# A change to a kernel

A Trainium2 kernel in raw Bass for eight cores. Each change is traced through the code before it is run; then its result is given, and at the end why.

## The inputs

From the reference program:

~~~python
kernel_name = 'mk_seq_preln_d1_jaxref_1024_773b11'
def setup_inputs(seed: int = 0):
    np.random.seed(seed)
    _w = jnp.asarray
    def _L0_attn_setup():
        import jax, jax.numpy as jnp
        import numpy as np
        key = jax.random.key(seed)
        ks = jax.random.split(key, 5)
        B, T, D = (4, 4096, 1024)
        x = jax.random.normal(ks[0], (B, T, D), dtype=jnp.float32)
        Wqkv = jax.random.normal(ks[1], (D, 3 * D), dtype=jnp.float32) * D ** (-0.5)
        bqkv = jax.random.normal(ks[2], (3 * D,), dtype=jnp.float32) * 0.02
        Wout = jax.random.normal(ks[3], (D, D), dtype=jnp.float32) * D ** (-0.5)
        bout = jax.random.normal(ks[4], (D,), dtype=jnp.float32) * 0.02
        return {'x': x, 'Wqkv': Wqkv, 'bqkv': bqkv, 'Wout': Wout, 'bout': bout}
    _L0_attn_in = _L0_attn_setup()
    def _L0_ffn_setup():
        import jax, jax.numpy as jnp
        import numpy as np
        LN_EPS = 1e-05
        def layer_norm(x, g, b):
            mu = jnp.mean(x, axis=-1, keepdims=True)
            var = jnp.mean(jnp.square(x - mu), axis=-1, keepdims=True)
            return (x - mu) * jax.lax.rsqrt(var + LN_EPS) * g + b
        def ternary_quant(w):
            scale = 1.0 / jnp.clip(jnp.mean(jnp.abs(w)), 1e-05)
            wq = jnp.clip(jnp.round(w * scale), -1.0, 1.0) / scale
            return w + jax.lax.stop_gradient(wq - w)
        key = jax.random.key(seed)
        ks = jax.random.split(key, 3)
        dim, hidden = (1024, 4096)
        B, S = (8, 1024)
        x = jax.random.normal(ks[0], (B, S, dim), dtype=jnp.float32)
        w1 = jax.random.normal(ks[1], (hidden, dim), dtype=jnp.float32) * 0.02
        w2 = jax.random.normal(ks[2], (dim, hidden), dtype=jnp.float32) * 0.02
        return {'x': x, 'ln1_g': jnp.ones((dim,), jnp.float32), 'ln1_b': jnp.zeros((dim,), jnp.float32), 'w1': w1, 'b1': jnp.zeros((hidden,), jnp.float32), 'ln2_g': jnp.ones((hidden,), jnp.float32), 'ln2_b': jnp.zeros((hidden,), jnp.float32), 'w2': w2, 'b2': jnp.zeros((dim,), jnp.float32)}
    _L0_ffn_in = _L0_ffn_setup()
    _d = {
        "L0_attn_x": _L0_attn_in["x"],
        "L0_attn_Wqkv": _L0_attn_in["Wqkv"],
        "L0_attn_bqkv": _L0_attn_in["bqkv"],
        "L0_attn_Wout": _L0_attn_in["Wout"],
        "L0_attn_bout": _L0_attn_in["bout"],
        "L0_ffn_ln1_g": _L0_ffn_in["ln1_g"],
        "L0_ffn_ln1_b": _L0_ffn_in["ln1_b"],
        "L0_ffn_w1": _L0_ffn_in["w1"],
        "L0_ffn_b1": _L0_ffn_in["b1"],
        "L0_ffn_ln2_g": _L0_ffn_in["ln2_g"],
        "L0_ffn_ln2_b": _L0_ffn_in["ln2_b"],
        "L0_ffn_w2": _L0_ffn_in["w2"],
        "L0_ffn_b2": _L0_ffn_in["b2"],
    }
    _x0 = _d["L0_attn_x"]
    _d["L0_attn_x"] = jax.random.normal(jax.random.fold_in(jax.random.key(seed), 1), (8, 4096, 1024), dtype=_x0.dtype)
    del _x0
    return _d
~~~

## The kernel

This version passes the check below. Parts that the changes do not touch are left out, as marked.

~~~python
import numpy as np
import ml_dtypes
from contextlib import ExitStack
import concourse.bass as bass
import concourse.mybir as mybir
from concourse.bass_utils import run_bass_kernel_spmd
F32 = mybir.dt.float32
BF16 = mybir.dt.bfloat16
FP8 = mybir.dt.float8e4
I8 = mybir.dt.int8
AF = mybir.ActivationFunctionType
ALU = mybir.AluOpType
AX = mybir.AxisListType
D = 1024
H = 4096
E3 = 3 * D
EPS = 1e-5
C_BQ = 0
C_G1 = 8
C_B1L = 16
C_B1F = 24
C_G2 = 56
C_B2L = 88
N_COLS = 120
NQ1 = 20
NK = 4
class Sem:
    def __init__(self, nc, es, name):
        self.h = es.enter_context(nc.semaphore(name))
        self.name = name
        self.n = 0
    def inc(self, inst, k=1):
        inst.then_inc(self.h, k)
        self.n += k
        return inst
def build_program(T):
    NT = T // 128
    NG = NT // 4
    nc = bass.Bass("TRN2", target_bir_lowering=False)
    x_d = nc.dram_tensor("x", [T, D], F32, kind="ExternalInput").ap()
    wqkv_d = nc.dram_tensor("wqkv", [D, E3], F32, kind="ExternalInput").ap()
    wout_d = nc.dram_tensor("wout", [D, D], F32, kind="ExternalInput").ap()
    w1t_d = nc.dram_tensor("w1t", [D, H], F32, kind="ExternalInput").ap()
    w2t_d = nc.dram_tensor("w2t", [H, D], F32, kind="ExternalInput").ap()
    cols_d = nc.dram_tensor("cols", [128, N_COLS], F32, kind="ExternalInput").ap()
    bkv_d = nc.dram_tensor("bkv", [1, 2 * D], F32, kind="ExternalInput").ap()
    bout_d = nc.dram_tensor("bout", [1, D], F32, kind="ExternalInput").ap()
    b2_d = nc.dram_tensor("b2", [1, D], F32, kind="ExternalInput").ap()
    out_d = nc.dram_tensor("out", [T, D], F32, kind="ExternalOutput").ap()
    x2_d = nc.dram_tensor("x2scr", [T, D], F32, kind="Internal").ap()
    zs_d = nc.dram_tensor("zscr", [4 * 128, 8 * 512], BF16, kind="Internal").ap()
# ... lines 52 to 57 left out
    def sb(name, shape, dtype):
        return es.enter_context(nc.sbuf_tensor(name, shape, dtype))
    with nc.sbuf_tensor("z1T", [128, 8 * T], BF16) as z1T:
# ... lines 61 to 63 left out
    sb("pad_z23", [128, 2 * 8 * 512], BF16)
    t1w = sb("t1w", [128, 16 * 512], FP8)
    t2w = sb("t2w", [128, 16 * 512], FP8)
    t3w = sb("t3w", [128, 16 * 512], FP8)
    t4w = sb("t4w", [128, 16 * 512], FP8)
    identb = sb("identb", [128, 128], BF16)
    onesf = sb("onesf", [128, 128], F32)
# ... lines 71 to 81 left out
    def sbA(name, shape, dtype):
        return esA.enter_context(nc.sbuf_tensor(name, shape, dtype))
# ... lines 84 to 87 left out
    with nc.sbuf_tensor("kb4", [128, 4 * D], F32) as kb4:
# ... lines 89 to 93 left out
    with nc.sbuf_tensor("brow", [1, 2 * D], F32) as brow:
# ... lines 95 to 102 left out
    def sbB(name, shape, dtype):
        return esB.enter_context(nc.sbuf_tensor(name, shape, dtype))
    w1q = sbB("w1q", [128, 8 * H], FP8)
    w2q = sbB("w2q", [128, 32 * D], FP8)
    sbB("pad_wq", [128, 8 * D], BF16)
    wout = sbB("wout_sb", [128, 8 * D], BF16)
# ... lines 109 to 118 left out
    def sbC(name, shape, dtype):
        return esC.enter_context(nc.sbuf_tensor(name, shape, dtype))
# ... lines 121 to 136 left out
    tps = p1.enter_context(nc.psum_tensor("tps", [128, D], BF16))
    mis = p1.enter_context(nc.psum_tensor("mis", [128, 512], F32))
    kvps = [p1.enter_context(nc.psum_tensor(f"kvps{i}", [128, D], F32)) for i in range(3)]
    p1.close()
    p2 = ExitStack()
    q0ps = p2.enter_context(nc.psum_tensor("q0ps", [128, 512], F32))
    p2.enter_context(nc.psum_tensor("pad_mis2", [128, 512], F32))
    q1ps = p2.enter_context(nc.psum_tensor("q1ps", [128, 512], F32))
    zps = p2.enter_context(nc.psum_tensor("zps", [128, 1024], BF16))
    patt = [p2.enter_context(nc.psum_tensor(f"patt{i}", [128, D], F32)) for i in range(2)]
# ... lines 147 to 149 left out
    y1p0 = p3.enter_context(nc.psum_tensor("y1p0", [128, 512], F32))
    p3.enter_context(nc.psum_tensor("pad_mis3", [128, 512], F32))
    y1p1 = p3.enter_context(nc.psum_tensor("y1p1", [128, 512], F32))
    y2x = p3.enter_context(nc.psum_tensor("y2x", [128, 512], F32))
    y2p = [p3.enter_context(nc.psum_tensor(f"y2p{i}", [128, D], F32)) for i in range(2)]
    p3.close()
    y1p = [y1p0, y1p1]
    def S(name):
        return Sem(nc, es, name)
# ... lines 159 to 175 left out
    atm = S("atm"); xbd = S("xbd"); x2d = S("x2d"); rsd = S("rsd"); r2d = S("r2d"); z1d = S("z1d"); zpm = S("zpm")
    zev = S("zev"); q2d = S("q2d")
    y1d = S("y1d"); gld = S("gld"); sqd = S("sqd"); aqd = S("aqd"); h4d = S("h4d"); asd = S("asd")
    smm = S("smm"); vr2 = S("vr2"); sd2 = S("sd2"); y2d = S("y2d"); od = S("od")
    zst = [S(f"zst{i}") for i in range(4)]
    zld = [S(f"zld{i}") for i in range(4)]
    td = S("td"); ssd = S("ssd"); y2r = S("y2r")
    xb2 = S("xb2"); csm = S("csm"); rwd = S("rwd"); bcm = S("bcm"); cbd = S("cbd")
    wseq = [("m1", i) for i in range(32)] + [("m2", i) for i in range(18)]
# ... lines 185 to 188 left out
    NW = len(wseq)
# ... lines 190 to 197 left out
    STEP_M2 = wstep[m2_last] + 1
    assert wstep[q1_first] >= STEP_M1 + 3 and STEP_M2 + 1 < NT
    N1H = 2 * (32 - NQ1)
    NH = N1H + 2 * 32
    halves = [list(range(3 * t, min(3 * t + 3, NH))) for t in range(NT)]
    assert 3 * (NT - 2) >= NH
    def w1_src(i):
        c, qd = i // 4, i % 4
        return w1t_d[c * 128:(c + 1) * 128, qd * 1024:(qd + 1) * 1024]
    def w2_src(r):
        return w2t_d[r * 128:(r + 1) * 128, :]
    def w1_dst(i):
        c, qd = i // 4, i % 4
        return w1q[:, c * H + qd * 1024:c * H + (qd + 1) * 1024]
    def wslot(s):
        return wst[:, s * 1024:(s + 1) * 1024]
    def w2slot(h):
        return wst2[:, (h % 3) * 512:(h % 3 + 1) * 512]
    def half_src(h):
        if h < N1H:
            i, hh = NQ1 + h // 2, h % 2
            return w1_src(i)[:, hh * 512:(hh + 1) * 512]
        r, hh = (h - N1H) // 2, h % 2
        return w2_src(r)[:, hh * 512:(hh + 1) * 512]
    def half_dst(h):
        if h < N1H:
            i, hh = NQ1 + h // 2, h % 2
            return w1_dst(i)[:, hh * 512:(hh + 1) * 512]
        k = h - N1H
        return w2blk(k // 2, k % 2)
    def xslot(n):
        return xr[:, (n % 4) * D:(n % 4 + 1) * D]
    def x2slot(t):
        return x2r[:, (t % 4) * D:(t % 4 + 1) * D]
    def rows(dram, t):
        return dram[t * 128:(t + 1) * 128, :]
    def qblock(s, e, i):
        r, k = (e // 2, i) if s % 2 == 0 else (i, e // 2)
        o = r * 1024 + (e % 2) * 512 + k * 128
        return qT[:, o:o + 128]
    def qchunk(s, e):
        q4 = qT[:, :].rearrange("p (r k) -> p r k", r=4)
        if s % 2 == 0:
            return q4[:, e // 2, (e % 2) * 512:(e % 2 + 1) * 512]
        o = (e % 2) * 512 + (e // 2) * 128
        return q4[:, :, o:o + 128]
    def qpsum(s, e):
        if s == 0 and 2 <= e < 6:
            return patt[(e - 2) // 2][:, (e % 2) * 512:(e % 2 + 1) * 512]
        return qps[e % 2][:, :]
# ... lines 248 to 250 left out
    def kbuf(j):
        return kb4[:, j * D:(j + 1) * D] if j < NK else kb[:, :]
    def zslot(g):
        return g if g < 4 else 2 + g % 2
    def zgroup(slot):
        return z1T[:, slot * 4096:(slot + 1) * 4096]
    def ztile(n):
        zg = zgroup(n // 4).rearrange("p (c t) -> p c t", c=8)
        return zg[:, :, (n % 4) * 128:(n % 4 + 1) * 128]
    def zblock(n, c):
        o = (n // 4) * 4096 + c * 512 + (n % 4) * 128
        return z1T[:, o:o + 128]
    def zmoving(slot, c):
        return z1T[:, slot * 4096 + c * 512:slot * 4096 + (c + 1) * 512]
    def w2blk(r, hh):
        o = hh * 16384 + r * 512
        return w2q[:, o:o + 512]
    def hq(j, i):
        return h4T[:, :].rearrange("p (r t) -> p r t", r=32)[
            :, 16 * j:16 * j + 16, 256 * i:256 * i + 256]
    def s3d(st):
        return st[:, :].rearrange("p (r t) -> p r t", r=16)
    def left(p, r, u):
        o = u * 128
        if p in (1, 2):
            o += ((p - 1) * 16 + r) * 512
            return h4T[:, o:o + 128]
        if p in (4, 7):
            o += 256 + ((16 if p == 4 else 0) + r) * 512
            return h4T[:, o:o + 128]
        st = {3: s4t, 5: s1t, 6: s2t}[p]
        return st[:, r * 256 + o:r * 256 + o + 128]
    def right(p, r):
        if p == 1:
            return w2blk(r, 0)
        if p == 2:
            return w2blk(16 + r, 0)
        if p == 3:
            return w2blk(16 + r, 1)
        tw = {4: t4w, 5: t1w, 6: t2w, 7: t3w}[p]
        return tw[:, r * 512:(r + 1) * 512]
    def pbank(p, u):
        if p in (1, 6, 7):
            return y2p[0][:, u * 512:(u + 1) * 512]
        if p in (2, 5, 3):
            return y2p[1][:, u * 512:(u + 1) * 512]
        return y1p1[:, :] if u else y2x[:, :]
    pseq = [(p, u) for p in (1, 2, 4, 6, 5, 7, 3) for u in range(2)]
    reads = {(1, 0): [(0, 0)], (1, 1): [(1, 0)], (2, 0): [(0, 0)], (2, 1): [(1, 0)],
# ... lines 300 to 302 left out
    def y2_done(g):
        return 0 if g < 0 else 4 + 14 * g
    def rd_of(g, p, u):
        return 14 * (g - 1) + pseq.index((p, u)) + 1
    def out_order(g):
        return [4 * g + i for i in ((0, 1, 2, 3) if g == 0 else (2, 3, 0, 1))]
    stores = [t for g in range(NG) for t in out_order(g)]
    with es, nc.Block() as block:
        @block.sync
        def _(sy):
            def load_x(n):
                xl[n % 4].inc(sy.dma_start(out=xslot(n), in_=rows(x_d, n % NT)), 16)
            def store_z(g):
                sy.wait_ge(zev.h, 4 * g + 4)
                zst[g - 4].inc(sy.dma_start(out=zs_d[(g - 4) * 128:(g - 3) * 128, :],
                                            in_=zgroup(g)), 16)
            load_x(0)
# ... lines 320 to 329 left out
            for t in range(NT - 4):
                sy.wait_ge(x2s[t % 4].h, 16 * (t // 4 + 1))
                sy.wait_ge(z1d.h, t + 1)
                load_x(NT + t + 4)
                if t % 4 == 1 and 4 <= t // 4 - 1 < 7:
                    store_z(t // 4 - 1)
            for k in range(4):
# ... lines 337 to 345 left out
            for k, t in enumerate(stores):
# ... lines 347 to 351 left out
                g = k // 4
                if k % 4 == 3 and 1 <= g < 5:
                    sy.wait_ge(y1d.h, 32 * (g + 2))
                    sy.wait_ge(zst[g - 1].h, 16)
                    zld[g - 1].inc(sy.dma_start(out=zgroup(zslot(g + 3)),
                                                in_=zs_d[(g - 1) * 128:g * 128, :]), 16)
# ... lines 358 to 360 left out
        def _(gp):
# ... lines 362 to 368 left out
            def accumulate(u):
                gp.wait_ge(pd.h, u + 1)
                gp.wait_ge(acd.h, u + 1)
                acd.inc(gp.tensor_tensor(out=acc[:, :], in0=acc[:, :], in1=vb[:, :],
                                         op=ALU.add))
            for j in range(NT):
                if j >= 1:
# ... lines 376 to 389 left out
            def xb(t):
                n = NT + t
                if t == 0:
                    gp.wait_ge(boutl.h, 16)
                gp.wait_ge(xl[n % 4].h, 16 * (n // 4 + 1))
                xbd.inc(gp.tensor_tensor(out=xslot(n), in0=xslot(n), in1=boutb[:, :],
                                         op=ALU.add))
            def norm_add(s, e):
                gp.wait_ge(qrd.h, 8 * s + e + 1)
                b = sq[:, (e % 2) * 512:(e % 2 + 1) * 512]
                if e == 0:
                    if s >= 1:
                        gp.wait_ge(qnm.h, s)
                    nad.inc(gp.tensor_copy(out=nacc[:, :], in_=b))
                else:
                    gp.wait_ge(nad.h, 8 * s + e)
                    nad.inc(gp.tensor_tensor(out=nacc[:, :], in0=nacc[:, :], in1=b,
                                             op=ALU.add))
            for e in range(7):
                norm_add(0, e)
# ... lines 410 to 418 left out
            for g in range(NG):
                for m in range(32):
# ... lines 421 to 424 left out
                    if m == 0:
                        if g >= 2:
                            gp.wait_ge(smm.h, g - 1)
                        aqd.inc(gp.tensor_copy(out=a, in_=b))
                    else:
                        gp.wait_ge(aqd.h, k)
                        aqd.inc(gp.tensor_tensor(out=a, in0=a, in1=b, op=ALU.add))
                if g == 0:
                    gp.wait_ge(cbd.h, 2)
                for t in range(4) if g == 0 else ():
                    gp.wait_ge(x2l[t % 4].h, 16 * (t // 4 + 1))
                    xb2.inc(gp.tensor_tensor(out=x2slot(t), in0=x2slot(t),
                                             in1=beta2b[:, :], op=ALU.add))
        @block.scalar
        def _(sc):
# ... lines 440 to 442 left out
            def ln_std(n, tile_scale, tile_bias):
                st = stA[:, (n % 4) * 16:(n % 4 + 1) * 16]
                sc.wait_ge(bnd.h, n + 1)
                lsd.inc(sc.activation(out=st[:, 14:15], in_=st[:, 13:14], func=AF.Sqrt,
                                      scale=tile_scale, bias=tile_bias))
            def load_w(i):
                kind, ch = wseq[i]
                src = w2_src(ch) if kind == "m2" else w1_src(ch)
                wl[i % 4].inc(sc.dma_start(out=wslot(i % 4), in_=src), 16)
            def consume(i):
                kind, ch = wseq[i]
                sc.wait_ge(wl[i % 4].h, 16 * (i // 4 + 1))
                if kind == "q1":
# ... lines 456 to 459 left out
                    wca.inc(sc.activation(out=r8[:, (ch % 2) * 1024:(ch % 2 + 1) * 1024],
                                          in_=wslot(i % 4), func=AF.Identity,
                                          scale=mc[:, 1:2], bias=cst[:, 2:3]))
                else:
                    col = ch if kind == "m1" else 32 + ch
                    wca.inc(sc.activation(out=wslot(i % 4), in_=wslot(i % 4), func=AF.Abs,
                                          accum_out=wpart[:, col:col + 1]))
                if i >= 1 and i + 3 < NW:
                    sc.wait_ge(wca.h, i)
                    load_w(i + 3)
            def h1_norm(n):
                st = stA[:, (n % 4) * 16:(n % 4 + 1) * 16]
                sc.wait_ge(rsd.h, n + 1)
                if n >= 2:
                    sc.wait_ge(tpd.h, n - 1)
                h1d.inc(sc.activation(out=h1[:, (n % 2) * D:(n % 2 + 1) * D], in_=xslot(n),
                                      func=AF.Identity, scale=st[:, 15:16],
                                      bias=st[:, 13:14]))
            def k_norm(j):
                ks = kst[:, (j % 4) * 3:(j % 4 + 1) * 3]
                sc.wait_ge(kve.h, kv_pos[j, 0] + 1)
                sc.activation(out=jk[:, :], in_=kbuf(j), func=AF.Square,
                              accum_out=ks[:, 0:1])
                sc.drain()
                knd.inc(sc.activation(out=ks[:, 1:2], in_=ks[:, 0:1], func=AF.Sqrt))
            sc.wait_ge(cini.h, 1)
# ... lines 486 to 509 left out
            def load_w2(h):
                w2l[h % 3].inc(sc.dma_start(out=w2slot(h), in_=half_src(h)), 16)
            def round2(h):
# ... lines 513 to 515 left out
                if h >= 2:
                    sc.wait_ge(q2d.h, h - 1)
                k = 1 if h < N1H else 3
                r2d.inc(sc.activation(out=r82[:, (h % 2) * 512:(h % 2 + 1) * 512],
                                      in_=w2slot(h), func=AF.Identity,
                                      scale=mc[:, k:k + 1], bias=cst[:, 2:3]))
                if h >= 1 and h + 2 < NH:
                    sc.wait_ge(r2d.h, h)
                    load_w2(h + 2)
            def q_chunk(s, e):
                sc.wait_ge(qmm.h, 8 * s + e + 1)
                ps = qpsum(s, e)
                src = ps
                if s == 0 and e == 0:
                    sc.wait_ge(kvr.h, 1)
                    sc.wait_ge(tpd.h, NT)
                if s >= 1:
                    sc.wait_ge(atm.h, 4 * (s - 1) + e // 2 + 1)
                if s % 2 == 1:
                    src = ps.rearrange("p (r k) -> p r k", r=4)
                sc.activation(out=qchunk(s, e), in_=src, func=AF.Identity,
                              scale=kvc[:, e:e + 1], bias=kvc[:, 8 + e:9 + e])
                if s >= 1 or e >= 2:
                    sc.wait_ge(nad.h, 8 * s + e - 1)
                qrd.inc(sc.activation(out=sq[:, (e % 2) * 512:(e % 2 + 1) * 512],
                                      in_=ps, func=AF.Square,
                                      bias=cols[:, C_BQ + e:C_BQ + e + 1]))
            def z1_norm(t):
                st = stA[:, (t % 4) * 16:(t % 4 + 1) * 16]
                sc.wait_ge(rsd.h, NT + t + 1)
                if t == 0:
                    sc.wait_ge(knd.h, NT)
                if t >= 2:
                    sc.wait_ge(zpm.h, t - 1)
                z1d.inc(sc.activation(out=z1[:, (t % 2) * D:(t % 2 + 1) * D],
                                      in_=xslot(NT + t), func=AF.Identity,
                                      scale=st[:, 15:16], bias=st[:, 13:14]))
            def store_x2(t):
                x2s[t % 4].inc(sc.dma_start(out=rows(x2_d, t), in_=xslot(NT + t)), 16)
# ... lines 555 to 561 left out
            for t in range(NT):
                s, i = t // 4, t % 4
                if t == 0:
                    q_chunk(0, 7)
                elif (t - 1) // 4 + 1 < NG:
                    q_chunk((t - 1) // 4 + 1, 2 * ((t - 1) % 4) + 1)
                if t >= 1:
# ... lines 569 to 587 left out
            def square(k):
                m = k % 32
                sc.wait_ge(gld.h, k + 1)
                if k >= 2:
                    sc.wait_ge(aqd.h, k - 1)
                sqd.inc(sc.activation(out=sqb[:, (m % 2) * 512:(m % 2 + 1) * 512],
                                      in_=h4r[:, (m % 4) * 512:(m % 4 + 1) * 512],
                                      func=AF.Square))
            sc.wait_ge(atm.h, NT)
            sc.wait_ge(msc.h, 1)
            for g in range(NG):
                for m in range(32):
                    k = 32 * g + m
                    sc.wait_ge(y1d.h, k + 1)
                    if k >= 4:
                        sc.wait_ge(asd.h, k - 3)
                    gld.inc(sc.activation(out=h4r[:, (m % 4) * 512:(m % 4 + 1) * 512],
                                          in_=y1p[m % 2][:, :], func=AF.Gelu,
# ... lines 606 to 613 left out
                if g + 1 < NG:
                    sc.drain()
                    sc.activation(out=kst[:, 0:1], in_=cst[:, 2:3], func=AF.Gelu,
                                  bias=cst[:, 2:3])
        @block.tensor
        def _(te):
            def transposes(j):
                te.wait_ge(h1d.h, j + 1)
                if j >= 1:
                    te.wait_ge(hev.h, j)
                hs = h1[:, (j % 2) * D:(j % 2 + 1) * D]
                for c in range(8):
                    mm = te.transpose(out=tps[:, c * 128:(c + 1) * 128],
                                      in_=hs[:, c * 128:(c + 1) * 128],
                                      identity=identb[:, :])
                tpd.inc(mm)
            def kv_mm(j, v):
# ... lines 631 to 635 left out
                if idx >= 3:
                    te.wait_ge(kve.h, idx - 2)
                wls = vwl if v else kwl
                ps = kvps[idx % 3]
                for c in range(8):
# ... lines 641 to 675 left out
            def q_mm(s, e):
# ... lines 677 to 681 left out
                if k >= 8:
                    te.wait_ge(qrd.h, k - 1)
                elif k >= 6:
                    te.wait_ge(qrd.h, k - 5)
                for c in range(8):
# ... lines 687 to 704 left out
            def z_transposes(t):
                te.wait_ge(z1d.h, t + 1)
                if t >= 1:
                    te.wait_ge(zev.h, t)
                zs = z1[:, (t % 2) * D:(t % 2 + 1) * D]
                for c in range(8):
                    mm = te.transpose(out=zps[:, c * 128:(c + 1) * 128],
                                      in_=zs[:, c * 128:(c + 1) * 128],
                                      identity=identb[:, :])
                zpm.inc(mm)
            def query_norms(s):
                te.wait_ge(nad.h, 8 * s + 8)
                for k in range(4):
                    mm = te.matmul(out=mis[:, 16 + k:17 + k],
                                   lhsT=nacc[:, k * 128:(k + 1) * 128],
                                   rhs=onesf[:, 0:1], start=True, stop=True)
                qnm.inc(mm)
            def attn(s, i):
# ... lines 723 to 729 left out
                for c in range(8):
                    if i == 0:
                        te.wait_ge(qrd.h, 8 * s + c + 1)
                    if t == 0 and c == 6:
                        te.wait_ge(wol[1].h, 16 * 2)
                    if i == 0 and c == 7:
                        query_norms(s)
                    for hh in range(2):
# ... lines 738 to 744 left out
            te.wait_ge(acd.h, NT + 1)
            te.wait_ge(msc.h, 2)
            for e in range(8):
                mm = te.matmul(out=mis[:, 8 + e:9 + e], lhsT=acc[:, e * 128:(e + 1) * 128],
                               rhs=onesf[:, 0:1], start=True, stop=True)
            kvf.inc(mm)
            q_mm(0, 6)
            q_mm(0, 7)
            for t in range(NT):
                s, i = t // 4, t % 4
                if t == NT - 1:
                    column_sums(24, 32)
                attn(s, i)
                if s + 1 < NG:
                    q_mm(s + 1, 2 * i)
                    q_mm(s + 1, 2 * i + 1)
                elif t < NT - 1:
                    column_sums(8 * i, 8 * i + 8)
                if t >= 1:
                    z_transposes(t - 1)
            def y1_mm(g, m):
                k = 32 * g + m
                if m == 0:
                    te.wait_ge(zev.h, 4 * g + 4)
                    if g >= 4:
                        te.wait_ge(zld[g - 4].h, 16)
                if k == 0:
                    te.wait_ge(q1d.h, NQ1)
                    te.wait_ge(q2d.h, N1H)
                    te.wait_ge(rwd.h, 2)
                if k >= 2:
                    te.wait_ge(gld.h, k - 1)
                for c in range(8):
                    mm = te.matmul(out=y1p[m % 2][:, :],
                                   lhsT=w1q[:, c * H + m * 128:c * H + (m + 1) * 128],
                                   rhs=zmoving(zslot(g), c),
                                   start=(c == 0), stop=(c == 7))
                y1d.inc(mm)
            def product(g, p, u):
                if p == 1:
                    if g == 1:
                        te.wait_ge(od.h, 4)
                    else:
                        te.wait_ge(y2r.h, rd_of(g - 1, 7, u))
                    te.wait_ge(h4d.h, 32 * g + 16)
                elif p == 2:
                    if g >= 2:
                        te.wait_ge(y2r.h, rd_of(g - 1, 3, u))
                    te.wait_ge(h4d.h, 32 * g + 32)
                elif p in (6, 7, 5, 3):
                    before = {6: 1, 7: 6, 5: 2, 3: 5}[p]
                    te.wait_ge(ssd.h, 4 * (g - 1) + {5: 1, 6: 2, 7: 3, 3: 4}[p])
                    te.wait_ge(y2r.h, rd_of(g, before, u))
                if g == 1 and p in (4, 6, 5, 7):
                    te.wait_ge(td.h, {5: 1, 7: 2, 6: 3, 4: 4}[p])
                for r in range(16):
                    mm = te.matmul(out=pbank(p, u), lhsT=left(p, r, u), rhs=right(p, r),
                                   start=(r == 0 and p in (1, 2, 4, 5)),
                                   stop=(r == 15), skip_group_check=True)
                y2d.inc(mm)
            def statistics(g):
                te.wait_ge(aqd.h, 32 * g + 32)
                te.wait_ge(asd.h, 32 * g + 32)
                for i in range(4):
                    te.matmul(out=mis[:, 24 + i:25 + i],
                              lhsT=accs[:, (g % 2) * 512 + i * 128:(g % 2) * 512 + (i + 1) * 128],
                              rhs=onesf[:, 0:1], start=True, stop=True)
                    mm = te.matmul(out=mis[:, 28 + i:29 + i],
                                   lhsT=accq[:, (g % 2) * 512 + i * 128:(g % 2) * 512 + (i + 1) * 128],
                                   rhs=onesf[:, 0:1], start=True, stop=True)
                smm.inc(mm)
            def y2_mm(g, i):
                t = 4 * g + i
                if t >= 2:
                    te.wait_ge(od.h, t - 1)
                else:
                    te.wait_ge(cbd.h, 2)
                for m in range(32):
                    if i == 0:
                        te.wait_ge(h4d.h, 32 * g + m + 1)
                    for hh in range(2):
                        mm = te.matmul(out=y2p[t % 2][:, hh * 512:(hh + 1) * 512],
                                       lhsT=h4T[:, m * 512 + i * 128:m * 512 + (i + 1) * 128],
                                       rhs=w2blk(m, hh),
                                       start=(m == 0), stop=(m == 31))
                y2d.inc(mm)
            for g in range(NG):
                for m in range(32):
                    y1_mm(g, m)
                    if g == 0 and m == 2:
                        z_transposes(NT - 1)
                    if g == 0 and m == 8:
                        te.wait_ge(x2d.h, NT)
                        te.wait_ge(sell.h, 16)
                        for part in range(2):
                            for hh in range(2):
                                mm = te.matmul(out=y2p[1 - part][:, hh * 512:(hh + 1) * 512],
                                               lhsT=selb[0:4, part * 128:(part + 1) * 128],
                                               rhs=rowsb[0:4, hh * 512:(hh + 1) * 512],
# ... lines 844 to 856 left out
        def _(dv):
# ... lines 858 to 860 left out
            dv.memset(cst[:, 2:3], 0.0)
            cini.inc(dv.drain())
            def stats(n):
                st = stA[:, (n % 4) * 16:(n % 4 + 1) * 16]
                xs = xslot(n)
                dv.bn_stats(out=st[:, 0:6], in_=xs[:, 0:512])
                dv.bn_stats(out=st[:, 6:12], in_=xs[:, 512:1024])
                dv.drain()
                bnd.inc(dv.bn_aggr(out=st[:, 12:14], in_=st[:, 0:12]))
            def rstd(n):
                st = stA[:, (n % 4) * 16:(n % 4 + 1) * 16]
                dv.wait_ge(lsd.h, n + 1)
                dv.reciprocal(out=st[:, 15:16], in_=st[:, 14:15])
                dv.drain()
                rsd.inc(dv.scalar_tensor_tensor(out=st[:, 13:14], in0=st[:, 12:13],
                                                scalar=-1.0, in1=st[:, 15:16],
                                                op0=ALU.mult, op1=ALU.mult))
            def stats_a1(n):
                dv.wait_ge(xl[n % 4].h, 16 * (n // 4 + 1))
                stats(n)
            def clip1(q):
                dv.wait_ge(wca.h, q1_load[q] + 1)
                q1d.inc(dv.tensor_scalar(out=w1_dst(q),
                                         in0=r8[:, (q % 2) * 1024:(q % 2 + 1) * 1024],
                                         scalar1=1.0, scalar2=-1.0, op0=ALU.min,
                                         op1=ALU.max, saturate=False))
            def evac_t(n):
                dv.wait_ge(tpd.h, n + 1)
                hev.inc(dv.tensor_copy(out=ztile(n),
                                       in_=tps[:, :].rearrange("p (c t) -> p c t", c=8)))
            def evac_k(j):
                idx = kv_pos[j, 0]
                dv.wait_ge(kvm.h, idx + 1)
                if j > NK:
                    dv.wait_ge(knd.h, j)
                    dv.wait_ge(pd.h, j)
                kve.inc(dv.tensor_tensor(out=kbuf(j), in0=kvps[idx % 3][:, :],
                                         in1=bkvb[:, 0:D], op=ALU.add))
            def evac_v(j):
                idx = kv_pos[j, 1]
                dv.wait_ge(kvm.h, idx + 1)
                if j >= 1:
                    dv.wait_ge(acd.h, j + 1)
                kve.inc(dv.tensor_tensor(out=vb[:, :], in0=kvps[idx % 3][:, :],
                                         in1=bkvb[:, D:2 * D], op=ALU.add))
            def product(j):
                ks = kst[:, (j % 4) * 3:(j % 4 + 1) * 3]
                dv.wait_ge(knd.h, j + 1)
                dv.reciprocal(out=ks[:, 2:3], in_=ks[:, 1:2])
                dv.drain()
                pd.inc(dv.scalar_tensor_tensor(out=vb[:, :], in0=kbuf(j),
                                               scalar=ks[:, 2:3], in1=vb[:, :],
                                               op0=ALU.mult, op1=ALU.mult))
            def means(j):
                for w, at, last in ((0, STEP_M1, m1_last), (1, STEP_M2, m2_last)):
                    if j == at:
                        dv.wait_ge(wca.h, last + 1)
                        mrd.inc(dv.reduce_sum(out=mc[:, 8 + w:9 + w],
                                              in_=wpart[:, 32 * w:32 * w + 32], axis=AX.X))
                    if j == at + 2 or (j == NT and at + 2 == NT):
                        dv.wait_ge(mmm.h, w + 1)
                        dv.tensor_scalar(out=mc[:, 2 * w:2 * w + 1], in0=mis[:, w:w + 1],
                                         scalar1=1.0 / (H * D), scalar2=EPS,
                                         op0=ALU.mult, op1=ALU.max)
                        dv.drain()
                        msc.inc(dv.reciprocal(out=mc[:, 2 * w + 1:2 * w + 2],
                                              in_=mc[:, 2 * w:2 * w + 1]))
                        dv.drain()
            for n in range(3):
                stats_a1(n)
# ... lines 931 to 934 left out
            for j in range(NT):
                for u in range(NK) if j == NK else range(j - 1, j) if j > NK else ():
                    evac_v(u)
                    product(u)
# ... lines 939 to 943 left out
                if j + 2 < NT:
                    evac_t(j + 2)
                for i in (of_step[j - 1] if j >= 1 else []):
                    if wseq[i][0] == "q1":
                        clip1(wseq[i][1])
                means(j)
                if j == 4:
                    dv.wait_ge(coll.h, 16)
                    g3 = gb4[:, :].rearrange("p (r k) -> p r k", k=4)
                    for k0, c0 in ((0, C_G2), (2, C_B2L)):
                        src = cols[:, c0:c0 + 32]
                        dv.tensor_copy(out=g3[:, :, k0], in_=src)
                        dv.drain()
                        last = dv.tensor_tensor(out=g3[:, :, k0 + 1], in0=src,
                                                in1=g3[:, :, k0], op=ALU.subtract)
                    gbd.inc(last)
            evac_v(NT - 1)
            product(NT - 1)
            for i in of_step[NT - 1]:
                if wseq[i][0] == "q1":
                    clip1(wseq[i][1])
            means(NT)
            def clip2(h):
                dv.wait_ge(r2d.h, h + 1)
                if h == N1H:
                    dv.wait_ge(kvm.h, 2 * NT)
                q2d.inc(dv.tensor_scalar(out=half_dst(h),
                                         in0=r82[:, (h % 2) * 512:(h % 2 + 1) * 512],
                                         scalar1=1.0, scalar2=-1.0, op0=ALU.min,
                                         op1=ALU.max, saturate=False))
            def z_evac(t):
                dv.wait_ge(zpm.h, t + 1)
                for c in range(8):
                    last = dv.tensor_scalar(
                        out=zblock(t, c),
                        in0=zps[:, c * 128:(c + 1) * 128],
                        scalar1=cols[:, C_G1 + c:C_G1 + c + 1],
                        scalar2=cols[:, C_B1L + c:C_B1L + c + 1],
                        op0=ALU.mult, op1=ALU.add)
                zev.inc(last)
            def residual(s, i):
                t = 4 * s + i
                dv.wait_ge(atm.h, t + 1)
                dv.wait_ge(xbd.h, t + 1)
                x2d.inc(dv.scalar_tensor_tensor(
                    out=xslot(NT + t), in0=patt[t % 2][:, :],
                    scalar=qst[:, (s % 2) * 8 + 4 + i:(s % 2) * 8 + 5 + i],
                    in1=xslot(NT + t), op0=ALU.mult, op1=ALU.add))
                dv.drain()
            dv.wait_ge(kvf.h, 1)
            dv.tensor_copy(out=kvc[:, 0:8], in_=mis[:, 8:16])
            dv.drain()
            kvr.inc(dv.tensor_tensor(out=kvc[:, 8:16], in0=kvc[:, 0:8],
                                     in1=cols[:, C_BQ:C_BQ + 8], op=ALU.mult))
            for t in range(NT):
                s, i = t // 4, t % 4
                if i == 0:
                    dv.wait_ge(qns.h, s + 1)
                    dv.reciprocal(out=qst[:, (s % 2) * 8 + 4:(s % 2) * 8 + 8],
                                  in_=qst[:, (s % 2) * 8:(s % 2) * 8 + 4])
                    dv.drain()
                if t == NT - 1:
                    dv.wait_ge(csm.h, 1)
                    for hh in range(2):
                        rwd.inc(dv.tensor_copy(out=rowsb[0:4, hh * 512:(hh + 1) * 512],
                                               in_=qps[hh][0:4, :]))
                residual(s, i)
                for h in halves[t][:2]:
                    clip2(h)
                stats(NT + t)
                if t >= 1:
                    z_evac(t - 1)
                rstd(NT + t)
                for h in halves[t][2:]:
                    clip2(h)
            def h4_chunk(g, m):
                k = 32 * g + m
                a = accs[:, (g % 2) * 512:(g % 2 + 1) * 512]
                hr = h4r[:, (m % 4) * 512:(m % 4 + 1) * 512]
                dv.wait_ge(gld.h, k + 1)
                if m == 0 and g >= 1:
                    dv.wait_ge(y2d.h, y2_done(g - 1))
                h4d.inc(dv.tensor_scalar(out=h4T[:, m * 512:(m + 1) * 512], in0=hr,
                                         scalar1=cols[:, C_G2 + m:C_G2 + m + 1],
                                         scalar2=None, op0=ALU.mult))
                if m == 0:
                    if g >= 2:
                        dv.wait_ge(smm.h, g - 1)
                    asd.inc(dv.tensor_copy(out=a, in_=hr))
                else:
                    dv.wait_ge(asd.h, k)
                    asd.inc(dv.tensor_tensor(out=a, in0=a, in1=hr, op=ALU.add))
            def tail(g, i):
                t = 4 * g + i
                sv = sB[:, (g % 2) * 32:(g % 2 + 1) * 32]
                xs = x2slot(t)
                dv.wait_ge(xb2.h, t + 1)
                dv.scalar_tensor_tensor(out=xs, in0=cs2b[:, :], scalar=sv[:, 28 + i:29 + i],
                                        in1=xs, op0=ALU.mult, op1=ALU.add)
                dv.wait_ge(y2d.h, t + 1)
                dv.drain()
                od.inc(dv.scalar_tensor_tensor(out=xs, in0=y2p[t % 2][:, :],
                                               scalar=sv[:, 24 + i:25 + i], in1=xs,
                                               op0=ALU.mult, op1=ALU.add))
            def weight_sum(out, in0, in1):
                for q in range(4):
                    f = slice(q * 2048, (q + 1) * 2048)
                    last = dv.tensor_tensor(out=out[:, f], in0=in0[:, f], in1=in1[:, f], saturate=False,
                                            op=ALU.subtract)
                td.inc(last)
                dv.drain()
            def moments(g):
                sv = sB[:, (g % 2) * 32:(g % 2 + 1) * 32]
                dv.wait_ge(smm.h, g + 1)
                dv.tensor_scalar(out=sv[:, 0:4], in0=mis[:, 24:28], scalar1=1.0 / H,
                                 scalar2=None, op0=ALU.mult)
                dv.tensor_scalar(out=sv[:, 4:8], in0=mis[:, 28:32], scalar1=1.0 / H,
                                 scalar2=EPS, op0=ALU.mult, op1=ALU.add)
                dv.drain()
                dv.tensor_tensor(out=sv[:, 8:12], in0=sv[:, 0:4], in1=sv[:, 0:4],
                                 op=ALU.mult)
                dv.drain()
                vr2.inc(dv.tensor_tensor(out=sv[:, 12:16], in0=sv[:, 4:8], in1=sv[:, 8:12],
                                         op=ALU.subtract))
            def factors(g):
                sv = sB[:, (g % 2) * 32:(g % 2 + 1) * 32]
                dv.wait_ge(sd2.h, g + 1)
                dv.reciprocal(out=sv[:, 20:24], in_=sv[:, 16:20])
                dv.drain()
                dv.tensor_scalar(out=sv[:, 24:28], in0=sv[:, 20:24], scalar1=mc[:, 2:3],
                                 scalar2=None, op0=ALU.mult)
                dv.scalar_tensor_tensor(out=sv[:, 28:32], in0=sv[:, 0:4], scalar=-1.0,
                                        in1=sv[:, 20:24], op0=ALU.mult, op1=ALU.mult)
                dv.drain()
            def constants(g, i):
                t = 4 * g + i
                xs = x2slot(t)
                dv.scalar_tensor_tensor(out=xs, in0=cs2b[:, :],
                                        scalar=sB[:, (g % 2) * 32 + 28 + i:(g % 2) * 32 + 29 + i],
                                        in1=xs, op0=ALU.mult, op1=ALU.add)
                dv.drain()
                dv.tensor_tensor(out=xs, in0=xs, in1=beta2b[:, :], op=ALU.add)
                dv.drain()
            def add_product(g, p, u):
                dv.wait_ge(y2d.h, y2_done(g - 1) + pseq.index((p, u)) + 1)
                for i, hh in reads[p, u]:
                    if p == 1:
                        dv.wait_ge(x2l[i].h, 16 * (g + 1))
                        dv.wait_ge(x2l[i + 2].h, 16 * (g + 1))
                    xs = x2slot(i)[:, hh * 512:(hh + 1) * 512]
                    last = dv.scalar_tensor_tensor(
                        out=xs, in0=pbank(p, u),
                        scalar=sB[:, (g % 2) * 32 + 24 + i:(g % 2) * 32 + 25 + i],
                        in1=xs, op0=ALU.mult, op1=ALU.add)
                y2r.inc(last)
                if p in (7, 3):
                    od.inc(dv.drain())
                else:
                    dv.drain()
            for g in range(NG):
                for m in range(32):
                    h4_chunk(g, m)
                    if g == 0 and m == 2:
                        z_evac(NT - 1)
                    if g == 0 and m == 9:
                        dv.wait_ge(bcm.h, 1)
                        cbd.inc(dv.tensor_scalar(out=cs2b[:, :], in0=y2p[1][:, :],
                                                 scalar1=mc[:, 2:3], scalar2=None,
                                                 op0=ALU.mult))
                        dv.wait_ge(bcm.h, 2)
                        dv.wait_ge(b2l.h, 16)
                        cbd.inc(dv.scalar_tensor_tensor(out=beta2b[:, :], in0=y2p[0][:, :],
                                                        scalar=mc[:, 2:3], in1=beta2b[:, :],
                                                        op0=ALU.mult, op1=ALU.add))
                if g == 0:
                    for k in range(4):
                        dv.wait_ge(zst[k].h, 16)
                    weight_sum(t1w, w2q[:, 16384:24576], w2q[:, 0:8192])
                    moments(0)
                    weight_sum(t3w, w2q[:, 24576:32768], w2q[:, 16384:24576])
                    factors(0)
                    tail(0, 0)
                    tail(0, 1)
                    weight_sum(t2w, w2q[:, 24576:32768], t1w)
                    tail(0, 2)
                    weight_sum(t4w, w2q[:, 8192:16384], t2w)
                    tail(0, 3)
                    continue
                dv.drain()
                ssd.inc(dv.tensor_tensor(out=s3d(s1t), in0=hq(0, 1), in1=hq(1, 1), op=ALU.add))
                dv.drain()
                ssd.inc(dv.tensor_tensor(out=s3d(s2t), in0=s3d(s1t), in1=hq(0, 0),
                                         op=ALU.subtract))
                moments(g)
                ssd.inc(dv.tensor_tensor(out=hq(0, 1), in0=hq(0, 0), in1=hq(0, 1),
                                         op=ALU.subtract))
                ssd.inc(dv.tensor_tensor(out=s3d(s4t), in0=hq(1, 0), in1=s3d(s2t),
                                         op=ALU.subtract))
                factors(g)
                for p in (1, 2, 4):
                    for u in range(2):
                        add_product(g, p, u)
                for u in range(2):
                    constants(g, u)
                    add_product(g, 6, u)
                for u in range(2):
                    constants(g, 2 + u)
                    add_product(g, 5, u)
                for p in (7, 3):
                    for u in range(2):
                        add_product(g, p, u)
    return nc
def _shard_inputs(inputs):
    def f32(name):
        return np.asarray(inputs[name], dtype=np.float32)
    def col(v):
        return v.reshape(-1, 128).T
    bqkv = f32("L0_attn_bqkv")
    x = f32("L0_attn_x")
    cols = np.concatenate(
        [col(bqkv[0:D]), col(f32("L0_ffn_ln1_g")), col(f32("L0_ffn_ln1_b")),
         col(f32("L0_ffn_b1")), col(f32("L0_ffn_ln2_g")), col(f32("L0_ffn_ln2_b"))], axis=1)
    common = {
        "wqkv": np.ascontiguousarray(f32("L0_attn_Wqkv")),
        "wout": np.ascontiguousarray(f32("L0_attn_Wout")),
        "w1t": np.ascontiguousarray(f32("L0_ffn_w1").T),
        "w2t": np.ascontiguousarray(f32("L0_ffn_w2").T),
        "cols": np.ascontiguousarray(cols),
        "bkv": np.ascontiguousarray(bqkv[D:3 * D].reshape(1, 2 * D)),
        "bout": np.ascontiguousarray(f32("L0_attn_bout").reshape(1, D)),
        "b2": np.ascontiguousarray(f32("L0_ffn_b2").reshape(1, D)),
    }
    per_core = []
    for b in range(x.shape[0]):
        m = {"x": np.ascontiguousarray(x[b])}
# ... lines 1179 to 1181 left out
def kernel(**inputs):
    per_core = _shard_inputs(inputs)
    T = per_core[0]["x"].shape[0]
    nc = build_program(T)
    res = run_bass_kernel_spmd(nc, per_core, core_ids=list(range(len(per_core))))
    return np.stack([r["out"] for r in res.results], axis=0)
~~~

## The check

Each version is built for the chip and then run in the instruction-level simulator with its race detector on. The run must end, and the outputs must be finite and agree with the reference within bounds. A version can fail by a data race, a semaphore race, a deadlock, NaN or inf, wrong values, a read of memory that it has not written, or a refusal by the build. The simulator fills memory that was never written with NaN and refuses most reads of bytes that still belong to an earlier tile.

## Change 1, to the kernel above

~~~diff
--- before.py
+++ after.py
@@ -791,6 +791,8 @@
                     if g >= 2:
                         te.wait_ge(y2r.h, rd_of(g - 1, 3, u))
                     te.wait_ge(h4d.h, 32 * g + 32)
+                elif p == 4 and u == 0:
+                    te.wait_ge(asd.h, 32 * g + 32)
                 elif p in (6, 7, 5, 3):
                     before = {6: 1, 7: 6, 5: 2, 3: 5}[p]
                     te.wait_ge(ssd.h, 4 * (g - 1) + {5: 1, 6: 2, 7: 3, 3: 4}[p])
@@ -990,6 +992,16 @@
                     scalar=qst[:, (s % 2) * 8 + 4 + i:(s % 2) * 8 + 5 + i],
                     in1=xslot(NT + t), op0=ALU.mult, op1=ALU.add))
                 dv.drain()
+            def weight_sum(p, q):
+                f = slice(q * 2048, (q + 1) * 2048)
+                b12, b21, b22 = (w2q[:, a:a + 8192] for a in (16384, 8192, 24576))
+                out, in0, in1 = {5: (t1w, b12, w2q[:, 0:8192]), 7: (t3w, b22, b12),
+                                 6: (t2w, b22, t1w), 4: (t4w, b21, t2w)}[p]
+                last = dv.tensor_tensor(out=out[:, f], in0=in0[:, f], in1=in1[:, f],
+                                        saturate=False, op=ALU.subtract)
+                if q == 3:
+                    td.inc(last)
+                    dv.drain()
             dv.wait_ge(kvf.h, 1)
             dv.tensor_copy(out=kvc[:, 0:8], in_=mis[:, 8:16])
             dv.drain()
@@ -1016,6 +1028,11 @@
                 rstd(NT + t)
                 for h in halves[t][2:]:
                     clip2(h)
+                if t == NT - 2:
+                    dv.wait_ge(zst[0].h, 16)
+                    weight_sum(5, 0)
+                if t == NT - 1:
+                    weight_sum(5, 1)
             def h4_chunk(g, m):
                 k = 32 * g + m
                 a = accs[:, (g % 2) * 512:(g % 2 + 1) * 512]
@@ -1026,13 +1043,19 @@
                 h4d.inc(dv.tensor_scalar(out=h4T[:, m * 512:(m + 1) * 512], in0=hr,
                                          scalar1=cols[:, C_G2 + m:C_G2 + m + 1],
                                          scalar2=None, op0=ALU.mult))
+                first = 3 if g == 0 else 0
+                src = a if m <= first else y2x[:, :]
+                dst = a if m < first or m == 31 else y2x[:, :]
+                if m >= 1:
+                    dv.wait_ge(asd.h, k)
+                if g == 0 and m == first:
+                    dv.wait_ge(zev.h, NT)
+                if m == 31 and g >= 2:
+                    dv.wait_ge(smm.h, g - 1)
                 if m == 0:
-                    if g >= 2:
-                        dv.wait_ge(smm.h, g - 1)
-                    asd.inc(dv.tensor_copy(out=a, in_=hr))
+                    asd.inc(dv.tensor_copy(out=dst, in_=hr))
                 else:
-                    dv.wait_ge(asd.h, k)
-                    asd.inc(dv.tensor_tensor(out=a, in0=a, in1=hr, op=ALU.add))
+                    asd.inc(dv.tensor_tensor(out=dst, in0=src, in1=hr, op=ALU.add))
             def tail(g, i):
                 t = 4 * g + i
                 sv = sB[:, (g % 2) * 32:(g % 2 + 1) * 32]
@@ -1045,13 +1068,6 @@
                 od.inc(dv.scalar_tensor_tensor(out=xs, in0=y2p[t % 2][:, :],
                                                scalar=sv[:, 24 + i:25 + i], in1=xs,
                                                op0=ALU.mult, op1=ALU.add))
-            def weight_sum(out, in0, in1):
-                for q in range(4):
-                    f = slice(q * 2048, (q + 1) * 2048)
-                    last = dv.tensor_tensor(out=out[:, f], in0=in0[:, f], in1=in1[:, f], saturate=False,
-                                            op=ALU.subtract)
-                td.inc(last)
-                dv.drain()
             def moments(g):
                 sv = sB[:, (g % 2) * 32:(g % 2 + 1) * 32]
                 dv.wait_ge(smm.h, g + 1)
@@ -1105,6 +1121,8 @@
                     h4_chunk(g, m)
                     if g == 0 and m == 2:
                         z_evac(NT - 1)
+                    if g == 0 and m in (14, 22):
+                        weight_sum(5, 2 + m // 22)
                     if g == 0 and m == 9:
                         dv.wait_ge(bcm.h, 1)
                         cbd.inc(dv.tensor_scalar(out=cs2b[:, :], in0=y2p[1][:, :],
@@ -1116,17 +1134,23 @@
                                                         scalar=mc[:, 2:3], in1=beta2b[:, :],
                                                         op0=ALU.mult, op1=ALU.add))
                 if g == 0:
-                    for k in range(4):
+                    dv.drain()
+                    for k in range(1, 4):
                         dv.wait_ge(zst[k].h, 16)
-                    weight_sum(t1w, w2q[:, 16384:24576], w2q[:, 0:8192])
+                    for q in range(3):
+                        weight_sum(7, q)
                     moments(0)
-                    weight_sum(t3w, w2q[:, 24576:32768], w2q[:, 16384:24576])
+                    weight_sum(7, 3)
                     factors(0)
                     tail(0, 0)
+                    for q in range(3):
+                        weight_sum(6, q)
                     tail(0, 1)
-                    weight_sum(t2w, w2q[:, 24576:32768], t1w)
+                    weight_sum(6, 3)
+                    for q in range(3):
+                        weight_sum(4, q)
                     tail(0, 2)
-                    weight_sum(t4w, w2q[:, 8192:16384], t2w)
+                    weight_sum(4, 3)
                     tail(0, 3)
                     continue
                 dv.drain()
~~~

### Trace

1. Hunks in order.
 - `product`: p=4, u=0 gains `te.wait_ge(asd.h, 32 * g + 32)`.
 - `weight_sum(p, q)` is redefined per 2048-column quarter over t1w..t4w and w2q, with `td` at q=3.
 - Residual loop: quarters (5,0) at t=30 and (5,1) at t=31, after a `zst[0]` wait.
 - `h4_chunk`: the running sum moves from accs to the PSUM tile y2x, with `asd`, `zev` and `smm` waits rearranged.
 - The old `weight_sum` is removed.
 - Group 0 chunks: (5,2) and (5,3) at m=14 and 22.
 - Group 0 tail: quarters interleaved with moments, factors and tails; a drain is added.

2. Sizes. T=4096, so NT=32 and NG=8. In the second phase q0ps, the pad, q1ps, zps and patt take banks 0, 1, 2, 3 and 4-7. In the third, y1p0, the pad, y1p1, y2x and y2p take the same places, so y2x shares bank 3 with zps. That bank carries the new traffic.

3. Trips of `h4_chunk` at g=0, `first`=3. m=0: dst=a, copy. m=1, 2: a to a. m=3: src=a, dst=y2x. m=4: y2x to y2x. m=31: src=y2x, dst=a. At g≥1, `first`=0: m=0 copies hr into y2x, m=1..30 stay in y2x, m=31 writes a. Each read follows a write under the same name, and all 32 chunks are counted once. `asd` still rises once per chunk, k+1 after chunk k.

4. Legality. y2x is F32, so VectorE writes 4-byte elements. Each add has one PSUM input (y2x) and one from h4r; at m=3 the inputs are a and hr. The Trainium skill permits one PSUM tensor input per VectorE instruction, and no instruction here has two.

5. Does VectorE read a sum not yet landed? For m≥1 `dv.wait_ge(asd.h, k)` stands before the add, and k counts the preceding chunk's increment. The Trainium skill warns that the pipeline flush alone does not protect a same-engine read after write; this semaphore wait does.

6. Can y2x at g=0 overwrite zps still in use? Writers of zps are the transposes; the last, `z_transposes(NT - 1)`, follows y1_mm(0,2). `z_evac(31)` comes on VectorE after chunk 2, waits `zpm` 32, reads zps and raises `zev` to 32. Chunk 3 then waits `zev.h, NT`, i.e. 32. That increment was queued before the wait, so it is reachable. Both the tensor writes and the evacuation are finished before the first y2x write. Chunks 0 to 2 stay in a, exactly because zps is live.

7. Can product(g,4,0) on TensorE write y2x while VectorE is accumulating? `pbank(4, 0)` is y2x, and only u=0 uses it; u=1 uses y1p1. The new wait asks for `asd` 32g+32, met by chunk 31, which is the last y2x read of the group. At g=1 that is 64. The wait's `elif` shadows nothing: p=4 had no branch in that chain, and the later `td` test at g=1 is a separate `if`.

8. Other direction: chunk 0 of group g+1 writes y2x. Before it, `add_product(g, 4, 0)` waited `y2d` for the product, read the bank, and ended with `dv.drain()`. Product (4,0) of g is therefore complete. At g=1 the prior access is chunk 31 of g=0, followed by the added `dv.drain()`. Nothing else printed in the third phase touches bank 3: statistics use mis, the column rows use y2p, y1 uses banks 0 and 2.

9. Bits. The product for p=4 has `start=(r == 0 and p in (1, 2, 4, 5))`, so it overwrites VectorE's leftovers in y2x, and later matmuls accumulate. The leftover sum does not enter.

10. accs reuse. The removed m=0 wait on `smm` g-1 protected a from statistics(g-2). a is now first written at m=31 for g≥1, and `if m == 31 and g >= 2: dv.wait_ge(smm.h, g - 1)` precedes that write. For g=2 it asks 1, already met for moments(0). For g=0 and g=1 the halves are new. statistics(g) reads a after `asd` 32g+32, which is the m=31 write itself.

11. Could the `asd` wait on TensorE close a cycle? Chunk 31 needs `gld` 32g+32 from y1_mm of the same group, `asd` of chunk 30, and `smm` g-1 of an older group. product(g,2,u), earlier in `pseq`, already waits h4d 32g+32, which sits directly before chunk 31's add. The lines ordering TensorE calls in the main loop are left out, yet none of these needs depends on product 4 of g. No cycle arises.

12. Weight differences. Blocks: b11 at 0, b21 at 8192, b12 at 16384, b22 at 24576. New: t1w=b12-b11, t3w=b22-b12, t2w=b22-t1w, t4w=b21-t2w; the old calls give the same four. Quarters 0..3 cover 8192 columns for each: p=5 at t=30, t=31, m=14 (2+0), m=22 (2+1); p=7 as 0-2 then 3; likewise 6 and 4.

13. Is w2q ready at t=30? N1H=24 and NH=88. `halves[29]` holds only h=87, so every half is clipped by t=29. Quarter 0 needs r 0..3, h=24..31, clipped around t=8 to 10, with drains in every `stats` since. Quarter 1 follows equally late.

14. Is t1w free at t=30? The pad's name places t1w at slot 4 of z1T; the lines before it are left out. That fits the pairing of four stores with four tiles. store_z(4) is issued at sync t=21 after `zev` 20, from z_evac(19) at VectorE t=20. `dv.wait_ge(zst[0].h, 16)` guards the write. Sync's needs up to t=21 (`x2s`, `z1d` 22) come from residual steps well before 30, so the wait is reachable. y1_mm(4) reads slot 2 through the reload, not slot 4. The other three tiles still wait on zst 1..3 before writing.

15. `td` order: 5, 7, 6, 4 give 1, 2, 3, 4, matching `{5: 1, 7: 2, 6: 3, 4: 4}`. Each increment rides on the last quarter; VectorE's queue is FIFO per the Trainium skill. t2w reads t1w after the drain at m=22; t4w reads t2w after (6,3)'s drain.

16. Group 0 tail: moments, factors and tails keep their order; tail(0,0) still comes after factors(0). TensorE's wait for `od` is delayed only, as no inserted quarter waits on TensorE.

17. Weighing: the riskiest access is y2x in bank 3. It is closed by `dv.wait_ge(zev.h, NT)` at first use, the `asd` wait before product 4, and add_product's drain before the next group. No fault was found; the forecast is a pass, with residual doubt over left-out allocation lines.

Verdict before the run: it passes the check (chance of passing: 88 in 100).

### Result

The version passed the check.

## Why change 1 passed

A near version failed with a data race:

~~~text
RaceCondition: Single-core race (core 0)
WRITE(y2x) without proper synchronization with prior op READ(zps) which is DVE instruction #903, but this WRITE is only synchronized with DVE instructions through #902.
Prior Instruction I-13898 : DVE TensorScalarPtr out=[dt.bfloat16@z1T_set+29056:[[32768, 128], [1, 128]]] in=[dt.bfloat16@zps_set:[[1024, 128], [1, 128]], dt.float32@cols_sb_set+8:[[120, 128], [1, 1]], dt.float32@cols_sb_set+16:[[120, 128], [1, 1]]] op0=AluOpType.mult reverse0=False op1=AluOpType.add reverse1=False apply_transpose=False is_tensor_scalar_addr=False is_scalar_tensor_tensor=False is_tensor_tensor_scan=False negate_second_output=False 
[cut]
~~~

From that version to this one:

~~~diff
--- before.py
+++ after.py
@@ -1049,4 +1049,6 @@
                 if m >= 1:
                     dv.wait_ge(asd.h, k)
+                if g == 0 and m == first:
+                    dv.wait_ge(zev.h, NT)
                 if m == 31 and g >= 2:
                     dv.wait_ge(smm.h, g - 1)
~~~

The weak point is bank 3. y2x stands in the place that zps held, and `z_evac(NT - 1)` still reads zps inside group 0, after chunk 2. The running sum stays in accs for m=0 to 2, and the first y2x write is chunk 3's add. Before it, `dv.wait_ge(zev.h, NT)` asks for 32, which the last of `z_evac(31)`'s eight operations raises.

The near version lacks only that wait. Its message names WRITE(y2x) against READ(zps). The reader writes z1T at 29056 = 7·4096 + 3·128, with cols+8 and cols+16, so it is c=0 of `z_evac(31)`. Chunk 3's other late wait is `dv.wait_ge(asd.h, k)` with k=3, met by chunk 2's add, which is likely #902. The evacuation starts at #903, outside that wait. The rule comes from the message: even on one engine, the write must be synchronised with the earlier read.

Later reuse is closed by `te.wait_ge(asd.h, 32 * g + 32)` before product (4,0), by `dv.drain()` in `add_product`, and by the added drain after group 0.

The near version on a chip: not run. Eight VectorE operations lie between that read and the write.

The trace in hindsight. The forecast was right. Step 6 decided it: it found the live zps, the `zev` count of 32 and the wait before chunk 3, and the near version's race falls on that pair. No step's conclusion is found false, but two clauses are too wide. In step 4 the adds at m=1 and 2 of group 0 also take a and hr, with no y2x input. In step 7 chunk 31 makes only the running sum's last read of y2x: `add_product(g, 4, 0)` reads y2x later in the same group, as step 8 says.

Some steps lean on left-out lines, among them step 2 for the bank start, step 11 for the order of TensorE calls, and step 14 for t1w in slot 4, inferred from the pad's name. The pass shows no race or deadlock in these places in the simulator; it says nothing about the chip.

To carry over. When a running sum moves into a PSUM tile that reuses another tile's bank, list the old tile's last readers, on the same engine too, and check that a wait at the first new write counts the increment after those reads, or, for readers on the writing engine, that an explicit drain stands between them and that write; the accumulator's own semaphore need not cover them.
